# A change to a kernel

A Trainium2 kernel in raw Bass. Each change is traced through the code before it is run; then its result is given, and at the end why.

## The inputs

From the reference program:

~~~python
kernel_name = 'mk_adj_preln_d1_adj_r2_12b02e'
~~~

The reference program's inputs, by name, type and shape:

~~~text
x: float32 [8, 1024, 256]
adj: float32 [8, 1024, 1024]
L0_gnn_W1: float32 [512, 256]
L0_gnn_b1: float32 [512]
L0_gnn_gamma: float32 [512]
L0_gnn_beta: float32 [512]
L0_gnn_W2: float32 [256, 512]
L0_gnn_b2: float32 [256]
~~~

## The kernel

This version passes the check below. Parts that the changes do not touch are left out, as marked.

~~~python
from contextlib import ExitStack
import concourse.bass as bass
from concourse import mybir
ALU = mybir.AluOpType
ACT = mybir.ActivationFunctionType
RMAX = bass.bass_isa.ReduceOp.max
F32 = mybir.dt.float32
F16 = mybir.dt.float16
BF16 = mybir.dt.bfloat16
U32 = mybir.dt.uint32
P = 128
BANK = 512
HI, LO = 0, 1
H0_SCALE = 2.0 ** 8
PT_SCALE = 2.0 ** -7
W_SCALE = 2.0 ** 8
ZN_SCALE = 2.0 ** 4
XW_SCALE = 2.0 ** -7
BIAS_ROOM = 2.0 ** -8
# ... lines 20 to 23 left out
class Batch:
    def __init__(self, loop, offset):
        self.loop, self.offset, self.slot = loop, offset, offset % 2
    def next(self, k):
        return Batch(self.loop, self.offset + k)
    def index(self):
        return self.loop + self.offset
    def count(self, per_batch, more):
        return self.loop * per_batch + (self.offset * per_batch + more)
# ... lines 33 to 39 stand in the diff
    T = C // P
    DT = DIN // P
    HT_ = DH // P
    assert C == 1024 and T == 8 and DIN == DOUT == 256 and DH == BANK and N % 2 == 0 and N >= 4
    ONE = DIN
    LO_AT = DIN + 8
    HL = LO_AT + DIN
    GROUPS = 4
    GT = T // GROUPS
    QUARTERS = 4
    QT = T // QUARTERS
    X_STEPS, Z_STEPS, N_STEPS = 11, 11, 5
    EARLY_DEGREES = (3, 5)
# ... lines 53 to 59 stand in the diff
        def sb(name, shape, dt=F32):
            return ctx.enter_context(nc.sbuf_tensor(name, shape, dt))
        def sem(name):
            return ctx.enter_context(nc.semaphore(name))
        adj_in = sb("adj_in", [P, T, C])
        inc = sb("incidence", [P, 2, T, C], BF16)
        inc_t = sb("incidence_t", [P, 2, T, T, P], BF16)
        x_in = sb("x_in", [P, T, DIN])
        u = sb("h0_ring", [P, 2, GT, DIN])
        h0 = sb("h0_split", [P, T, HL], F16)
        res = sb("residual", [P, 2, T, DOUT])
# ... lines 71 to 80 left out
        b2_row = sb("b2_row", [P, DOUT])
        bw_row = sb("bias_w2_row", [P, DOUT])
# ... lines 83 to 85 left out
        x_ln = sb("x_ln", [P, 7, T])
        z_ln = sb("z_ln", [P, 7, T])
        deg = sb("node_degree", [P, T])
        dn_tmp = sb("dn_tmp", [P, 3, T])
        dn1 = sb("dn_conv1", [P, 2, T])
        dn2 = sb("dn_conv2", [P, 2, T])
# ... lines 92 to 102 stand in the diff
        beta_cols = zs[:, 0:2, :, :].rearrange("p r s h -> p (r s h)").bitcast(F32)[:, 0:HT_ * P].rearrange("p (t m) -> p t m", m=P)
        acc_ring = ctx.enter_context(nc.psum_tensor("acc", [P, RING, BANK], F32))
        def place(stage, b, i):
            first = isinstance(b.loop, int) and b.offset == 0
            opening = isinstance(b.loop, int) and b.offset < 2
# ... lines 108 to 127 stand in the diff
        x_loaded = sem("x_loaded")
        w_loaded = sem("w_loaded")
        adj_loaded = [sem(f"adj_loaded{q}") for q in range(QUARTERS)]
        x_first = sem("x_first")
        weights_loaded = sem("weights_loaded")
        w1_loaded = sem("w1_loaded")
        rows_loaded = sem("rows_loaded")
        stored = [sem(f"stored{q}") for q in range(QUARTERS)]
        ones_set = sem("ones_set")
        max_here = sem("max_here")
        max_all = sem("max_all")
        bias_step = sem("bias_step")
# ... lines 140 to 145 stand in the diff
        beta_ready = sem("beta_ready")
        gamma_w2 = sem("gamma_w2")
        bias_done = sem("bias_done")
        bias_read = sem("bias_read")
# ... lines 150 to 152 left out
        x_step = sem("x_step")
        u_ready = sem("u_ready")
        h0_hi = sem("h0_hi")
        h0_ready = sem("h0_ready")
        x_added = sem("x_added")
        res_ready = sem("res_ready")
        inc_ready = sem("inc_ready")
        deg_done = sem("deg_done")
        dn_step = sem("dn_step")
# ... lines 162 to 166 left out
        b_done = sem("b_done")
# ... lines 168 to 170 left out
        c_drained = sem("c_drained")
        z_relu = sem("z_relu")
        z_stat = sem("z_stat")
        z_step = sem("z_step")
        zs_hi = sem("zs_hi")
        zs_ready = sem("zs_ready")
# ... lines 177 to 186 left out
        def rows(ap, b):
            if isinstance(b.loop, int):
                part = ap[b.offset:b.offset + 1]
            else:
                part = ap[bass.ds(b.index(), 1)]
            return part.rearrange("b (p t) d -> p (b t) d", t=T)
        block = ctx.enter_context(nc.Block())
# ... lines 194 to 207 stand in the diff
                    first = adj[bass.ds(b.index(), 1), 0, :]
                sp.dma_start(edge_w[:, :], first.to_broadcast([P, C])).then_inc(w_loaded, 16)
            def transpose_inc(b, q):
                ts = slice(QT * q, QT * (q + 1))
                sp.dma_start_transpose(inc_t[:, b.slot, ts, :, :].rearrange("p a k c -> p (a k) c"),
                                       inc[:, b.slot, ts, :].rearrange("p a e -> p (a e)"))\
                    .then_inc(inc_t_ready[q], 16)
            def transpose_z(b, q):
                slot = QT * q % ZRING
                sp.dma_start_transpose(zt[:, QT * q:QT * (q + 1), :, :].rearrange("p a k c -> p (a k) c"),
                                       zs[:, slot:slot + QT, :, :].rearrange("p a b h -> p (a b h)"))\
                    .then_inc(zt_ready[q], 16)
# ... lines 220 to 222 left out
            def step(b, load=True, turn_h=True, turn_z=True):
                if turn_h:
                    load_edge_weights(b.next(2))
                for q in range(QUARTERS):
                    if turn_z:
                        sp.wait_ge(zs_ready, b.count(T, T + QT * (q + 1)))
                    if turn_h and q == QUARTERS - 1:
                        sp.wait_ge(inc_ready, b.count(QUARTERS, 3 * QUARTERS) * QT)
                    sp.wait_ge(out_ready, b.count(QUARTERS, q + 1) * QT)
# ... lines 232 to 234 left out
                if turn_h:
                    for q in range(QUARTERS):
                        transpose_inc(b.next(2), q)
                if load:
# ... lines 239 to 275 stand in the diff
            for n in range(N - 3):
                step(Batch(0, n))
            step(Batch(0, N - 3), load=False)
            step(Batch(0, N - 2), load=False, turn_h=False)
            step(Batch(0, N - 1), load=False, turn_h=False, turn_z=False)
            for q in range(QUARTERS):
                sp.wait_ge(stored[q], 16 * N)
# ... lines 283 to 324 stand in the diff
                b = Batch(0, 0)
                order = [(ct, et) for ct in range(CT_FIRST) for et in range(T)]
                order += [(ct, et) for et in range(T) for ct in range(CT_FIRST, T)]
                pe.wait_ge(ones_set, 1)
                for ct, et in order:
                    if et == 0:
                        pe.wait_ge(inc_ready, ct + 1)
                        pe.wait_ge(h0_ready, ct // GT + 1)
                    acc = bank("A", b, et)
                    cols = slice(P * et, P * (et + 1))
                    nc.tensor.matmul(acc[:, 0:ONE + 1], inc[:, b.slot, ct, cols], h0[:, ct, 0:ONE + 1],
                                     start=(ct == 0), stop=False)
                    last = nc.tensor.matmul(acc[:, 0:DIN], inc[:, b.slot, ct, cols], h0[:, ct, LO_AT:HL],
# ... lines 338 to 348 stand in the diff
                        for dt in range(DT):
                            acc = bank("B", b, 2 * half + dt)
                            for part in (HI, LO):
                                last = nc.tensor.matmul(acc[:, :], edge[:, et, part, P * dt:P * (dt + 1)],
                                                        inc_t[:, b.slot, 4 * half:4 * (half + 1), et, :],
# ... lines 354 to 376 stand in the diff
                    cols = slice(P * et, P * (et + 1))
                    for ct in range(T):
                        nc.tensor.matmul(acc[:, 0:ONE + 1], inc[:, b.slot, ct, cols], h0[:, ct, 0:ONE + 1],
                                         start=(ct == 0), stop=False)
                        last = nc.tensor.matmul(acc[:, 0:DIN], inc[:, b.slot, ct, cols], h0[:, ct, LO_AT:HL],
                                                start=False, stop=(ct == T - 1))
                    last.then_inc(a_done, 1)
            def stage_b(b):
                for j in range(4):
# ... lines 386 to 392 left out
                    for et in range(T):
                        if j == 0:
                            pe.wait_ge(t1_ready, b.count(T, et + 1))
                        for part in (HI, LO):
                            last = nc.tensor.matmul(acc[:, :], edge[:, et, part, P * dt:P * (dt + 1)],
                                                    inc_t[:, b.slot, 4 * half:4 * (half + 1), et, :],
                                                    start=(et == 0 and part == HI), stop=(et == T - 1 and part == LO))
                    last.then_inc(b_done, 1)
            def stage_c(b):
                if isinstance(b.loop, int) and b.offset == 0:
# ... lines 403 to 408 stand in the diff
                    k = 0
                    for dt in range(DT):
                        for left, right in ((HI, HI), (HI, LO), (LO, HI)):
                            last = nc.tensor.matmul(acc[:, :], pt[:, dt, left, P * t:P * (t + 1)],
                                                    w1s[:, dt, right, :], start=(k == 0), stop=(k == 3 * DT - 1))
                            k += 1
                    last.then_inc(c_done, 1)
# ... lines 416 to 452 left out
            def stage_f(b):
                final = isinstance(b.loop, int) and b.offset == N - 1
                for ct in range(T):
                    if final:
                        pe.wait_ge(t2_ready, b.count(T, ct + 1))
                    else:
                        pe.wait_ge(c_drained, b.next(1).count(T, ct + 1))
                    acc = bank("F", b, ct)
                    for et in range(T):
                        if ct == 0:
                            pe.wait_ge(t2_ready, b.count(T, et + 1))
                        for part in (HI, LO):
                            last = nc.tensor.matmul(acc[:, 0:DOUT], inc_t[:, b.slot, ct, et, :],
                                                    edge[:, et, part, :],
                                                    start=(et == 0 and part == HI), stop=(et == T - 1 and part == LO))
                    last.then_inc(f_done, 1)
# ... lines 469 to 475 stand in the diff
                stage_b(Batch(0, n + 1))
                stage_e(Batch(0, n))
                stage_c(Batch(0, n + 1))
# ... lines 479 to 489 left out
        def _(act):
            def copy(o, i, **kw):
                return nc.scalar.activation(o, i, ACT.Copy, **kw)
            def root_x(b):
                act.wait_ge(x_step, b.count(X_STEPS, 4))
                nc.scalar.activation(x_ln[:, 1, :], x_ln[:, 0, :], ACT.Sqrt).then_inc(x_step, 1)
            def h0_tiles(b, g):
                if g == 0:
# ... lines 498 to 516 stand in the diff
                        act.wait_ge(zt_ready[(t - ZRING) // QT], b.count(16, 16))
                    else:
                        wait_reuse(act, zt_ready[(t if t + ZRING >= T else t + ZRING) // QT], b.count(16, 0))
                by = dict(scale=z_ln[:, 4, t:t + 1], bias=z_ln[:, 6, t:t + 1])
                nc.scalar.activation(zs[:, t % ZRING, HI, :], z[:, t, :], ACT.Identity, **by)
                nc.scalar.activation(z[:, t, :], z[:, t, :], ACT.Identity, **by).then_inc(zs_hi, 1)
            def drain_b(b, j):
                act.wait_ge(b_done, b.count(4, j + 1))
                if j == 0:
                    wait_reuse(act, c_done, b.count(T, 0))
                dt, half = j % 2, j // 2
                copy(pt[:, dt, HI, BANK * half:BANK * (half + 1)], bank("B", b, j), scale=PT_SCALE).then_inc(pt_hi, 1)
# ... lines 529 to 545 left out
            def z_relu_tile(b, t):
                act.wait_ge(c_drained, b.count(T, t + 1))
                nc.scalar.activation(z[:, t, :], z[:, t, :], ACT.Relu).then_inc(z_relu, 1)
            def root_z(b):
                act.wait_ge(z_step, b.count(Z_STEPS, 4))
                nc.scalar.activation(z_ln[:, 1, :], z_ln[:, 0, :], ACT.Sqrt).then_inc(z_step, 1)
# ... lines 552 to 569 left out
            def t1_hi_part(b, et):
                act.wait_ge(be_step, b.count(4, 2 * (et // (T // 2)) + 2))
                copy(edge[:, et, HI, :], bank("A", b, et)[:, 0:DIN], scale=be[:, b.slot, et:et + 1]).then_inc(t1_hi, 1)
# ... lines 573 to 580 left out
            nc.scalar.activation(x_ln[:, 1, 0:T // 2], x_ln[:, 0, 0:T // 2], ACT.Sqrt).then_inc(x_half, 1)
            act.wait_ge(x_half, X_STEPS)
            for g in range(GROUPS // 2):
                relu_tiles(b0, g)
                h0_hi_part(b0, g)
            act.wait_ge(x_step, 4)
            nc.scalar.activation(x_ln[:, 1, T // 2:T], x_ln[:, 0, T // 2:T], ACT.Sqrt).then_inc(x_step, 1)
            act.wait_ge(x_step, X_STEPS)
# ... lines 589 to 633 stand in the diff
                phase_b(Batch(0, n + 1), Batch(0, n + 2))
                phase_e(Batch(0, n))
                phase_c(Batch(0, n + 1))
# ... lines 637 to 644 left out
        def _(dve):
# ... lines 646 to 660 left out
            def inverse_root(ln, step_sem, b, steps, scale, ts=slice(0, T)):
# ... lines 662 to 671 left out
                V.tensor_tensor(rstd, tmp, y, ALU.mult).then_inc(step_sem, 1)
                dve.wait_ge(step_sem, b.count(steps, 10))
                V.scalar_tensor_tensor(out=ln[:, 6, ts], in0=ln[:, 5, ts], scalar=-1.0, in1=rstd, op0=ALU.mult,
                                       op1=ALU.mult).then_inc(step_sem, 1)
            def x_stats(b):
                dve.wait_ge(x_loaded, b.count(16, 16))
                for t in range(T):
                    V.bn_stats(stat[:, t, :], x_in[:, t, :]).then_inc(x_stat, 1)
                variance(x_ln, x_stat, x_step, b, X_STEPS, DIN)
# ... lines 681 to 687 stand in the diff
                if q == 0:
                    wait_reuse(dve, e_done, b.count(T, -T))
                for ct in range(QT * q, QT * (q + 1)):
                    V.tensor_scalar(inc[:, b.slot, ct, :], adj_in[:, ct, :], 0.0, None,
                                    ALU.not_equal).then_inc(inc_ready, 1)
            def degree(b, ct):
                if ct == 0:
                    dve.wait_ge(w_loaded, b.count(16, 16))
                    dve.wait_ge(inc_ready, b.count(T, T))
                wait_reuse(dve, deg_done, b.count(T, ct))
                V.scalar_tensor_tensor(out=junk[:, :], in0=inc[:, b.slot, ct, :], scalar=1.0, in1=edge_w[:, :],
                                       op0=ALU.mult, op1=ALU.mult,
                                       accum_out=deg[:, ct:ct + 1]).then_inc(deg_done, 1)
            def node_inverse(b):
                dve.wait_ge(deg_done, b.count(T, T))
                V.tensor_scalar(dn_tmp[:, 0, :], deg[:, :], LEAST, None, ALU.max).then_inc(dn_step, 1)
                dve.wait_ge(dn_step, b.count(N_STEPS, 1))
                V.reciprocal(dn_tmp[:, 1, :], dn_tmp[:, 0, :]).then_inc(dn_step, 1)
                dve.wait_ge(dn_step, b.count(N_STEPS, 2))
# ... lines 707 to 712 stand in the diff
            def second_degree_factor(b):
                V.tensor_scalar(dn2[:, b.slot, :], dn_tmp[:, 2, :], wr[:, 5:6], None, ALU.mult).then_inc(dn_step, 1)
            def b_lo(b, j):
                dve.wait_ge(pt_hi, b.count(4, j + 1))
                dt, half = j % 2, j // 2
                cols = slice(BANK * half, BANK * (half + 1))
                V.scalar_tensor_tensor(out=pt[:, dt, LO, cols], in0=bank("B", b, j), scalar=PT_SCALE,
                                       in1=pt[:, dt, HI, cols], op0=ALU.mult, op1=ALU.subtract).then_inc(pt_ready, 1)
# ... lines 721 to 741 left out
            def drain_c(b, t):
                dve.wait_ge(c_done, b.count(T, t + 1))
                V.scalar_tensor_tensor(out=z[:, t, :], in0=bank("C", b, t)[:, :], scalar=dn1[:, b.slot, t:t + 1],
                                       in1=b1_row[:, :], op0=ALU.mult, op1=ALU.add).then_inc(c_drained, 1)
            def z_stats(b, t):
                dve.wait_ge(z_relu, b.count(T, t + 1))
                V.bn_stats(stat[:, t, :], z[:, t, :]).then_inc(z_stat, 1)
# ... lines 749 to 758 left out
            def z_lo(b, t):
                dve.wait_ge(zs_hi, b.count(T, t + 1))
                V.tensor_tensor(zs[:, t % ZRING, LO, :], z[:, t, :], zs[:, t % ZRING, HI, :],
                                ALU.subtract).then_inc(zs_ready, 1)
# ... lines 763 to 806 left out
            def edge_inverse(b, half):
                hs = slice(T // 2 * half, T // 2 * (half + 1))
                dve.wait_ge(a_done, b.count(T, T // 2 * (half + 1)))
                V.tensor_scalar(be_cnt[:, hs], counts(b, half), 1.0, None, ALU.max).then_inc(be_step, 1)
                dve.wait_ge(be_step, b.count(4, 2 * half + 1))
                V.reciprocal(be[:, b.slot, hs], be_cnt[:, hs]).then_inc(be_step, 1)
            def t1_lo_part(b, et):
                dve.wait_ge(t1_hi, b.count(T, et + 1))
                V.scalar_tensor_tensor(out=edge[:, et, LO, :], in0=bank("A", b, et)[:, 0:DIN],
                                       scalar=be[:, b.slot, et:et + 1], in1=edge[:, et, HI, :],
                                       op0=ALU.mult, op1=ALU.subtract).then_inc(t1_ready, 1)
            def phase_a(b, bz):
                for et in range(T):
                    if et % (T // 2) == 0:
                        edge_inverse(b, et // (T // 2))
# ... lines 822 to 832 stand in the diff
                                ALU.bitwise_and).then_inc(step_sem, 1)
                dve.wait_ge(step_sem, 2)
                V.reciprocal(wr[:, i:i + 1], wp[:, i:i + 1]).then_inc(step_sem, 1)
                V.tensor_scalar(wr[:, 4 + i:5 + i], wp[:, i:i + 1], power, None, ALU.mult).then_inc(step_sem, 1)
                dve.wait_ge(step_sem, 4)
                V.tensor_scalar(wr[:, 2 + i:3 + i], wr[:, i:i + 1], W_SCALE, None, ALU.mult).then_inc(step_sem, 1)
            b0, nxt = Batch(0, 0), Batch(0, 1)
            lower, upper = slice(0, T // 2), slice(T // 2, T)
            dve.wait_ge(x_first, 16)
            for t in range(T // 2):
                V.bn_stats(stat[:, t, :], x_in[:, t, :]).then_inc(x_stat, 1)
            variance(x_ln, x_stat, x_half, b0, X_STEPS, DIN, lower)
            dve.wait_ge(x_loaded, 16)
            for t in range(T // 2, T):
                V.bn_stats(stat[:, t, :], x_in[:, t, :]).then_inc(x_stat, 1)
# ... lines 848 to 930 stand in the diff
                phase_e(Batch(0, n), Batch(0, n + 1))
                phase_c(Batch(0, n + 1))
# ... lines 933 to 945 left out
def kernel(x, adj, L0_gnn_W1, L0_gnn_b1, L0_gnn_gamma, L0_gnn_beta, L0_gnn_W2, L0_gnn_b2):
    import numpy as np
    import concourse.bacc as bacc
    from concourse.bass_utils import run_bass_kernel_spmd as run
# ... lines 950 to 955 stand in the diff
        "beta": np.ascontiguousarray(np.transpose(np.reshape(L0_gnn_beta, (-1, P)))),
        "w2t": np.ascontiguousarray(np.transpose(L0_gnn_W2)),
        "b2": np.ascontiguousarray(np.reshape(L0_gnn_b2, (1, -1))),
# ... lines 959 to 965 left out
~~~

## The check

Each version is built for the chip and then run in the instruction-level simulator with its race detector on. The run must end, and the outputs must be finite and agree with the reference within bounds. A version can fail by a data race, a semaphore race, a deadlock, NaN or inf, wrong values, a read of memory that it has not written, or a refusal by the build. The simulator fills memory that was never written with NaN and refuses most reads of bytes that still belong to an earlier tile. The race detector takes semaphore waits and drains, with what follows from them, as order. Queue order serves between TensorE's matmuls and transposes, except in the row-tile case below; on another engine it does not order a compute instruction's write after an earlier compute instruction's read, whatever the distance. It also counts as data races, when nothing orders them, two engines on one PSUM bank and 32-partition quadrant, reads included; two matmuls from different row tiles of one tiling mode into one bank and quadrant; and two Pool instructions in which different Q7 cores both read or both write the same 16 partitions, the cores being counted from each operand's start partition. A wait on an engine's compute instruction covers its earlier compute instructions. Most reads of SBUF or PSUM bytes last written under another tensor's name are refused, padding included.

## Change 1, to the kernel above

~~~diff
--- before.py
+++ after.py
@@ -33,7 +33,7 @@
 def wait_reuse(eng, sem, value):
     if not (isinstance(value, int) and value <= 0):
         eng.wait_ge(sem, value)
-def hypergraph_block(nc, x, adj, w1t, b1, gamma, beta, w2t, b2, out):
+def hypergraph_block(nc, x, adj, first_weights, w1t, b1, gamma, beta, w2t, b2, out):
     N, C, DIN = x.shape
     DH = w1t.shape[1]
     DOUT = w2t.shape[1]
@@ -53,7 +53,8 @@
     Z_BEHIND = 2
     ZRING = 6
     RING = 8
-    BIAS_BANK = (2 * T + 4) % 8
+    BIAS_BANK, DEGREE_BANK = 7, 6
+    WPARTS = 3
     CT_FIRST = 6
     PER_BATCH = 5 * T + 4
     with ExitStack() as ctx:
@@ -92,11 +93,14 @@
         be_cnt = sb("edge_count", [P, T])
         be = sb("edge_inverse", [P, 2, T])
         gb = sb("gamma_beta", [P, 2, HT_])
+        w_col = sb("first_weight_columns", [P, WPARTS, T])
+        w_part = sb("first_weight_parts", [P, T, WPARTS], BF16)
         wm = sb("weight_max", [P, 4])
         wall = sb("weight_max_all", [P, 2])
         wp = sb("weight_power", [P, 2])
         wr = sb("weight_factor", [P, 6])
         w1f = z[:, 0:2, :]
+        u_first = z[:, T // 2:T, :].rearrange("p a (k d) -> p (a k) d", d=DIN)
         spare = xw[:, :, :, :].rearrange("p t s o -> p (t s o)").bitcast(F32)
         w2f = spare[:, 0:HT_ * DOUT].rearrange("p (h o) -> p h o", o=DOUT)
         gf = spare[:, HT_ * DOUT:2 * HT_ * DOUT].rearrange("p (h o) -> p h o", o=DOUT)
@@ -108,20 +112,24 @@
             last = isinstance(b.loop, int) and b.offset == N - 1
             k = b.offset
             if stage == "A":
-                at = (0, 3 * T)[k] if opening else 8 * T + 4 + PER_BATCH * (k - 2)
+                at = (0, 2 * T + 4)[k] if opening else 8 * T + PER_BATCH * (k - 2)
             elif stage == "B":
-                at = T if first else 5 * T + PER_BATCH * (k - 1)
+                at = T if first else 4 * T + 4 + PER_BATCH * (k - 1)
             elif stage == "C":
-                at = T + 4 if first else 6 * T + 4 + PER_BATCH * (k - 1)
+                at = T + 4 if first else 6 * T + PER_BATCH * (k - 1)
             elif stage == "D":
-                at = 4 * T + PER_BATCH * k - (T if last else 0)
+                at = 3 * T + 4 + PER_BATCH * k - (T if last else 0)
             elif stage == "E":
-                at = 5 * T + 4 + PER_BATCH * k - (T + 4 if last else 0)
+                at = 5 * T + PER_BATCH * k - (T + 4 if last else 0)
             else:
-                at = 7 * T + 4 + PER_BATCH * k - (2 * T + 4 if last else 0)
+                at = 7 * T + PER_BATCH * k - (2 * T + 4 if last else 0)
             return (at + i) % RING
         def bank(stage, b, i):
             return acc_ring[:, place(stage, b, i), :]
+        def u_tile(b, t):
+            return u_first[:, t, :] if b.offset == 0 else u[:, t // GT % 2, t % GT, :]
+        def u_group(b, g):
+            return u_first[:, GT * g:GT * (g + 1), :] if b.offset == 0 else u[:, g % 2, :, :]
         def counts(b, half):
             at = place("A", b, T // 2 * half)
             return acc_ring[:, at:at + T // 2, ONE]
@@ -140,6 +148,11 @@
         w1_scale = sem("w1_scale")
         w2_scale = sem("w2_scale")
         x_half = sem("x_half")
+        z_half = sem("z_half")
+        col_loaded = sem("col_loaded")
+        col_step = sem("col_step")
+        first_degree = sem("first_degree")
+        deg_read = sem("deg_read")
         b2_loaded = sem("b2_loaded")
         res_base = sem("res_base")
         w2_loaded = sem("w2_loaded")
@@ -194,14 +207,18 @@
         @block.sync
         def _(sp):
             def load_x(b):
-                wait_reuse(sp, res_ready, b.count(T, 0))
+                if b.offset == 1:
+                    sp.wait_ge(x_added, T)
+                else:
+                    wait_reuse(sp, res_ready, b.count(T, 0))
                 sp.dma_start(x_in[:, :, :], rows(x, b)).then_inc(x_loaded, 16)
             def load_adj(b, q):
                 wait_reuse(sp, inc_ready, b.count(T, QT * (q + 1) - T))
                 sp.dma_start(adj_in[:, QT * q:QT * (q + 1), :],
                              rows(adj, b)[:, QT * q:QT * (q + 1), :]).then_inc(adj_loaded[q], 16)
             def load_edge_weights(b):
-                wait_reuse(sp, deg_done, b.count(T, 0))
+                if b.offset > 1:
+                    sp.wait_ge(deg_done, b.count(T, 0))
                 if isinstance(b.loop, int):
                     first = adj[b.offset:b.offset + 1, 0, :]
                 else:
@@ -239,37 +256,40 @@
                     load_x(b.next(3))
                     for q in range(QUARTERS):
                         load_adj(b.next(3), q)
-            x_rows = rows(x, Batch(0, 0))
+            b0, nxt = Batch(0, 0), Batch(0, 1)
+            x_rows = rows(x, b0)
             sp.dma_start(x_in[:, 0:T // 2, :], x_rows[:, 0:T // 2, :]).then_inc(x_first, 16)
             sp.dma_start(x_in[:, T // 2:T, :], x_rows[:, T // 2:T, :]).then_inc(x_loaded, 16)
+            for q in range(QUARTERS):
+                load_adj(b0, q)
+            sp.dma_start(gb[:, 1, :], beta).then_inc(weights_loaded, 16)
+            sp.dma_start(gb[:, 0, :], gamma).then_inc(weights_loaded, 16)
+            sp.dma_start(w_col[:, 0, :], first_weights).then_inc(col_loaded, 16)
+            sp.dma_start(w1f, w1t.rearrange("(t p) h -> p t h", p=P)).then_inc(w1_loaded, 16)
+            sp.dma_start(w2f, w2t.rearrange("(t p) o -> p t o", p=P)).then_inc(w2_loaded, 16)
             sp.dma_start(b2_row[:, :], b2.to_broadcast([P, DOUT])).then_inc(b2_loaded, 16)
-            for q in range(QUARTERS - 1):
-                load_adj(Batch(0, 0), q)
-            load_edge_weights(Batch(0, 0))
-            load_adj(Batch(0, 0), QUARTERS - 1)
             for q in range(2):
                 sp.wait_ge(inc_ready, QT * (q + 1))
-                transpose_inc(Batch(0, 0), q)
-            sp.dma_start(w1f, w1t.rearrange("(t p) h -> p t h", p=P)).then_inc(w1_loaded, 16)
+                transpose_inc(b0, q)
+            load_x(nxt)
             for q in range(2, QUARTERS):
                 sp.wait_ge(inc_ready, QT * (q + 1))
-                transpose_inc(Batch(0, 0), q)
-            load_x(Batch(0, 1))
+                transpose_inc(b0, q)
+            for q in range(QUARTERS):
+                load_adj(nxt, q)
             sp.dma_start(b1_row[:, :], b1.to_broadcast([P, DH])).then_inc(rows_loaded, 16)
-            sp.dma_start(gb[:, 1, :], beta).then_inc(weights_loaded, 16)
-            sp.dma_start(gb[:, 0, :], gamma).then_inc(weights_loaded, 16)
-            load_adj(Batch(0, 1), 0)
-            load_adj(Batch(0, 1), 1)
-            sp.dma_start(w2f, w2t.rearrange("(t p) o -> p t o", p=P)).then_inc(w2_loaded, 16)
-            load_adj(Batch(0, 1), 2)
-            load_adj(Batch(0, 1), 3)
-            load_edge_weights(Batch(0, 1))
-            for q in range(QUARTERS):
+            load_edge_weights(nxt)
+            for q in range(QUARTERS - 1):
                 sp.wait_ge(inc_ready, T + QT * (q + 1))
-                transpose_inc(Batch(0, 1), q)
-            for q in range(QUARTERS):
+                transpose_inc(nxt, q)
+            for q in range(2):
                 sp.wait_ge(zs_ready, QT * (q + 1))
-                transpose_z(Batch(0, 0), q)
+                transpose_z(b0, q)
+            sp.wait_ge(inc_ready, 2 * T)
+            transpose_inc(nxt, QUARTERS - 1)
+            for q in range(2, QUARTERS):
+                sp.wait_ge(zs_ready, QT * (q + 1))
+                transpose_z(b0, q)
             load_x(Batch(0, 2))
             for q in range(QUARTERS):
                 load_adj(Batch(0, 2), q)
@@ -283,42 +303,37 @@
         @block.gpsimd
         def _(pool):
             nc.gpsimd.memset(h0[:, :, ONE:ONE + 1], 1.0).then_inc(ones_set, 1)
-            def first_residual(b):
-                pool.wait_ge(b2_loaded, 16)
-                pool.wait_ge(x_loaded, b.count(16, 16))
-                for t in range(T):
-                    nc.gpsimd.tensor_tensor(res[:, b.slot, t, :], x_in[:, t, :], b2_row[:, :],
-                                            ALU.add).then_inc(res_base, 1)
-                pool.wait_ge(res_base, b.count(T, T))
+            def add_h0(b):
                 for t in range(T):
                     pool.wait_ge(u_ready, b.count(T, t + 1))
-                    part = res[:, b.slot, t, :]
-                    nc.gpsimd.tensor_tensor(part, part, u[:, t // GT % 2, t % GT, :], ALU.add).then_inc(x_added, 1)
+                    nc.gpsimd.tensor_tensor(x_in[:, t, :], x_in[:, t, :], u_tile(b, t), ALU.add).then_inc(x_added, 1)
                 pool.wait_ge(x_added, b.count(T, T))
-                pool.sem_inc(res_ready, T)
-            def residual(b):
-                for t in range(T):
-                    pool.wait_ge(u_ready, b.count(T, t + 1))
-                    nc.gpsimd.tensor_tensor(x_in[:, t, :], x_in[:, t, :], u[:, t // GT % 2, t % GT, :],
-                                            ALU.add).then_inc(x_added, 1)
-                pool.wait_ge(x_added, b.count(T, T))
+            def add_b2(b):
                 for t in range(T):
                     if t % QT == 0:
-                        pool.wait_ge(stored[t // QT], b.count(16, -16))
+                        wait_reuse(pool, stored[t // QT], b.count(16, -16))
                     nc.gpsimd.tensor_tensor(res[:, b.slot, t, :], x_in[:, t, :], b2_row[:, :],
                                             ALU.add).then_inc(res_ready, 1)
-            first_residual(Batch(0, 0))
+            b0, nxt = Batch(0, 0), Batch(0, 1)
+            pool.wait_ge(inc_ready, T)
+            pool.wait_ge(u_ready, T)
+            for t in range(T):
+                nc.gpsimd.tensor_tensor(res[:, 0, t, :], x_in[:, t, :], u_tile(b0, t), ALU.add).then_inc(x_added, 1)
             pool.wait_ge(max_here, 1)
-            nc.gpsimd.partition_all_reduce(wall[:, 0:1], wm[:, 0:1], P, RMAX).then_inc(max_all, 1)
+            nc.gpsimd.partition_all_reduce(wall[:, 0:2], wm[:, 0:2], P, RMAX).then_inc(max_all, 1)
+            pool.wait_ge(x_added, T)
+            pool.wait_ge(b2_loaded, 16)
+            for t in range(T):
+                nc.gpsimd.tensor_tensor(res[:, 0, t, :], res[:, 0, t, :], b2_row[:, :], ALU.add).then_inc(res_ready, 1)
             pool.wait_ge(w_hi, 1)
             nc.gpsimd.tensor_tensor(w1s[:, :, LO, :], w1f, w1s[:, :, HI, :], ALU.subtract).then_inc(w_ready, 1)
-            first_residual(Batch(0, 1))
-            pool.wait_ge(max_here, 2)
-            nc.gpsimd.partition_all_reduce(wall[:, 1:2], wm[:, 1:2], P, RMAX).then_inc(max_all, 1)
+            add_h0(nxt)
             pool.wait_ge(w_hi, 2)
             nc.gpsimd.tensor_tensor(w2s[:, :, LO, :], gf, w2s[:, :, HI, :], ALU.subtract).then_inc(w_ready, 1)
+            add_b2(nxt)
             for n in range(N - 2):
-                residual(Batch(0, n + 2))
+                add_h0(Batch(0, n + 2))
+                add_b2(Batch(0, n + 2))
         @block.tensor
         def _(pe):
             def first_stage_a():
@@ -338,11 +353,30 @@
                                             start=False, stop=(ct == T - 1))
                     if ct == T - 1:
                         last.then_inc(a_done, 1)
+            def bias_times_w2():
+                pe.wait_ge(beta_ready, 1)
+                pe.wait_ge(w2_loaded, 16)
+                for ht in range(HT_):
+                    last = nc.tensor.matmul(acc_ring[:, BIAS_BANK, 0:DOUT], beta_cols[:, ht, :], w2f[:, ht, :],
+                                            start=(ht == 0), stop=(ht == HT_ - 1))
+                last.then_inc(bias_done, 1)
+            def first_degrees():
+                pe.wait_ge(col_step, 5)
+                for ct in range(T):
+                    for et in range(T):
+                        last = nc.tensor.matmul(acc_ring[:, DEGREE_BANK, WPARTS * ct:WPARTS * (ct + 1)],
+                                                inc_t[:, 0, ct, et, :], w_part[:, et, :],
+                                                start=(et == 0), stop=(et == T - 1))
+                last.then_inc(first_degree, 1)
             def first_stage_b():
                 b = Batch(0, 0)
                 for half in range(2):
+                    if half == 1:
+                        bias_times_w2()
                     for q in (2 * half, 2 * half + 1):
                         pe.wait_ge(inc_t_ready[q], 16)
+                    if half == 1:
+                        first_degrees()
                     for et in range(T):
                         if half == 0:
                             pe.wait_ge(t1_ready, max(et + 1, 2))
@@ -354,23 +388,13 @@
                                                         start=(et == 0 and part == HI), stop=(et == T - 1 and part == LO))
                             if et == T - 1:
                                 last.then_inc(b_done, 1)
-            def bias_times_w2():
-                pe.wait_ge(beta_ready, 1)
-                pe.wait_ge(w2_loaded, 16)
-                pe.wait_ge(c_drained, 1)
-                for ht in range(HT_):
-                    last = nc.tensor.matmul(acc_ring[:, BIAS_BANK, 0:DOUT], beta_cols[:, ht, :], w2f[:, ht, :],
-                                            start=(ht == 0), stop=(ht == HT_ - 1))
-                last.then_inc(bias_done, 1)
             def stage_a(b):
                 opening = isinstance(b.loop, int) and b.offset < 2
                 pe.wait_ge(inc_ready, b.count(T, T))
                 pe.wait_ge(h0_ready, b.count(GROUPS, GROUPS))
                 for et in range(T):
                     if opening:
-                        pe.wait_ge(c_drained, min(et + 5, T))
-                        if et == 4:
-                            pe.wait_ge(bias_read, 1)
+                        pe.wait_ge(c_drained, et + 1)
                     else:
                         pe.wait_ge(out_ready, b.next(-2).count(T, et + 1))
                     acc = bank("A", b, et)
@@ -403,6 +427,10 @@
                     pe.wait_ge(w_ready, 1)
                 for t in range(T):
                     pe.wait_ge(pt_ready, b.count(4, 2 * (t // 4 + 1)))
+                    if isinstance(b.loop, int) and b.offset == 0 and place("C", b, t) == DEGREE_BANK:
+                        pe.wait_ge(deg_read, 1)
+                    if isinstance(b.loop, int) and b.offset == 0 and place("C", b, t) == BIAS_BANK:
+                        pe.wait_ge(bias_read, 1)
                     if not (isinstance(b.loop, int) and b.offset == 0):
                         pe.wait_ge(t2_ready, b.next(-1).count(T, t + 1))
                     acc = bank("C", b, t)
@@ -469,7 +497,6 @@
             first_stage_a()
             first_stage_b()
             stage_c(Batch(0, 0))
-            bias_times_w2()
             stage_a(Batch(0, 1))
             for n in range(N - 2):
                 stage_d(Batch(0, n))
@@ -498,19 +525,22 @@
                     act.wait_ge(x_step, b.count(X_STEPS, X_STEPS))
                 relu_tiles(b, g)
             def relu_tiles(b, g):
-                wait_reuse(act, x_added, b.count(T, GT * (g - 1)))
-                wait_reuse(act, h0_ready, b.count(GROUPS, g - 1))
+                if b.offset > 0:
+                    act.wait_ge(x_added, b.count(T, GT * (g - 1)))
+                    act.wait_ge(h0_ready, b.count(GROUPS, g - 1))
                 for i in range(GT):
                     t = GT * g + i
-                    nc.scalar.activation(u[:, g % 2, i, :], x_in[:, t, :], ACT.Relu, scale=x_ln[:, 4, t:t + 1],
+                    nc.scalar.activation(u_tile(b, t), x_in[:, t, :], ACT.Relu, scale=x_ln[:, 4, t:t + 1],
                                          bias=x_ln[:, 6, t:t + 1]).then_inc(u_ready, 1)
             def h0_hi_part(b, g):
                 act.wait_ge(u_ready, b.count(T, GT * (g + 1)))
                 if g == 0:
                     wait_reuse(act, a_done, b.count(T, 0))
-                copy(h0[:, GT * g:GT * (g + 1), 0:DIN], u[:, g % 2, :, :], scale=H0_SCALE).then_inc(h0_hi, 1)
+                copy(h0[:, GT * g:GT * (g + 1), 0:DIN], u_group(b, g), scale=H0_SCALE).then_inc(h0_hi, 1)
             def z_split(b, t):
-                if t == 0:
+                if t == 0 and b.offset == 0:
+                    act.wait_ge(z_half, Z_STEPS)
+                elif t == (T // 2 if b.offset == 0 else 0):
                     act.wait_ge(z_step, b.count(Z_STEPS, Z_STEPS))
                 if t % QT == 0:
                     if t >= ZRING:
@@ -589,45 +619,44 @@
             for g in range(GROUPS // 2, GROUPS):
                 relu_tiles(b0, g)
                 h0_hi_part(b0, g)
+            act.wait_ge(weights_loaded, 32)
+            act.wait_ge(w2_loaded, 16)
+            for ht in range(HT_):
+                last = copy(gf[:, ht, :], w2f[:, ht, :], scale=gb[:, 0, ht:ht + 1])
+            last.then_inc(gamma_w2, 1)
             for et in range(T):
                 t1_hi_part(b0, et)
             act.wait_ge(w1_scale, 5)
             copy(w1s[:, :, HI, :], w1f, scale=wr[:, 2:3])
             copy(w1f, w1f, scale=wr[:, 2:3]).then_inc(w_hi, 1)
+            root_x(b1_)
             drain_b(b0, 0)
             drain_b(b0, 1)
-            drain_b(b0, 2)
-            drain_b(b0, 3)
-            root_x(b1_)
-            h0_tiles(b1_, 0)
-            h0_hi_part(b1_, 0)
-            h0_tiles(b1_, 1)
-            h0_hi_part(b1_, 1)
-            h0_tiles(b1_, 2)
-            h0_hi_part(b1_, 2)
-            z_relu_tile(b0, 0)
-            z_relu_tile(b0, 1)
-            z_relu_tile(b0, 2)
-            h0_tiles(b1_, 3)
-            h0_hi_part(b1_, 3)
-            for t in range(3, T):
-                z_relu_tile(b0, t)
-            root_z(b0)
-            act.wait_ge(weights_loaded, 32)
-            act.wait_ge(w2_loaded, 16)
-            for ht in range(HT_):
-                last = copy(gf[:, ht, :], w2f[:, ht, :], scale=gb[:, 0, ht:ht + 1])
-            last.then_inc(gamma_w2, 1)
-            act.wait_ge(bias_done, 1)
-            act.wait_ge(b_done, 4)
-            z_split(b0, 0)
-            z_split(b0, 1)
+            for g in range(GROUPS):
+                h0_tiles(b1_, g)
+                h0_hi_part(b1_, g)
             act.wait_ge(w2_scale, 5)
             copy(w2s[:, :, HI, :], gf, scale=wr[:, 3:4])
             copy(gf, gf, scale=wr[:, 3:4]).then_inc(w_hi, 1)
-            for t in range(T):
-                if t >= 2:
-                    z_split(b0, t)
+            drain_b(b0, 2)
+            drain_b(b0, 3)
+            for t in range(T // 2 + 1):
+                z_relu_tile(b0, t)
+            act.wait_ge(z_half, 4)
+            nc.scalar.activation(z_ln[:, 1, 0:T // 2], z_ln[:, 0, 0:T // 2], ACT.Sqrt).then_inc(z_half, 1)
+            for t in range(T // 2 + 1, T):
+                z_relu_tile(b0, t)
+            z_split(b0, 0)
+            z_split(b0, 1)
+            act.wait_ge(z_step, 4)
+            nc.scalar.activation(z_ln[:, 1, T // 2:T], z_ln[:, 0, T // 2:T], ACT.Sqrt).then_inc(z_step, 1)
+            z_split(b0, 2)
+            z_split(b0, 3)
+            t1_hi_part(b1_, 0)
+            for t in range(T // 2, T):
+                z_split(b0, t)
+                t1_hi_part(b1_, t - T // 2 + 1)
+            for t in range(T // 2 + 1, T):
                 t1_hi_part(b1_, t)
             for n in range(N - 2):
                 phase_d(Batch(0, n))
@@ -681,7 +710,7 @@
             def h0_lo(b, g):
                 dve.wait_ge(h0_hi, b.count(GROUPS, g + 1))
                 ts = slice(GT * g, GT * (g + 1))
-                V.scalar_tensor_tensor(out=h0[:, ts, LO_AT:HL], in0=u[:, g % 2, :, :], scalar=H0_SCALE,
+                V.scalar_tensor_tensor(out=h0[:, ts, LO_AT:HL], in0=u_group(b, g), scalar=H0_SCALE,
                                        in1=h0[:, ts, 0:DIN], op0=ALU.mult, op1=ALU.subtract).then_inc(h0_ready, 1)
             def incidence(b, q):
                 dve.wait_ge(adj_loaded[q], b.count(16, 16))
@@ -707,6 +736,8 @@
                 V.scalar_tensor_tensor(out=dn_tmp[:, 2, :], in0=deg[:, :], scalar=0.0, in1=dn_tmp[:, 1, :],
                                        op0=ALU.is_gt, op1=ALU.mult).then_inc(dn_step, 1)
                 dve.wait_ge(dn_step, b.count(N_STEPS, 3))
+                if b.offset == 0:
+                    dve.wait_ge(w1_scale, 5)
                 V.tensor_scalar(dn1[:, b.slot, :], dn_tmp[:, 2, :], wr[:, 4:5], None, ALU.mult).then_inc(dn_step, 1)
                 if b.offset > 0:
                     second_degree_factor(b)
@@ -822,11 +853,20 @@
                     if et < Z_BEHIND:
                         z_lo(bz, T - Z_BEHIND + et)
                     t1_lo_part(b, et)
+            def split_weights():
+                dve.wait_ge(col_loaded, 16)
+                V.tensor_copy(w_part[:, :, 0], w_col[:, 0, :]).then_inc(col_step, 1)
+                for k in range(1, WPARTS):
+                    dve.wait_ge(col_step, 2 * k - 1)
+                    V.tensor_tensor(w_col[:, k, :], w_col[:, k - 1, :], w_part[:, :, k - 1],
+                                    ALU.subtract).then_inc(col_step, 1)
+                    dve.wait_ge(col_step, 2 * k)
+                    V.tensor_copy(w_part[:, :, k], w_col[:, k, :]).then_inc(col_step, 1)
             def largest(i, src):
                 return V.tensor_reduce(wm[:, i:i + 1], src, mybir.AxisListType.XY, ALU.max,
                                        apply_absolute_value=True)
             def factor(i, step_sem, power):
-                dve.wait_ge(max_all, i + 1)
+                dve.wait_ge(max_all, 1)
                 V.tensor_scalar(wall[:, i:i + 1], wall[:, i:i + 1], TINY, None, ALU.max).then_inc(step_sem, 1)
                 dve.wait_ge(step_sem, 1)
                 V.tensor_scalar(wp[:, i:i + 1].bitcast(U32), wall[:, i:i + 1].bitcast(U32), EXPONENT, None,
@@ -848,83 +888,99 @@
                 if t == T // 2 + 1:
                     inverse_root(x_ln, x_half, b0, X_STEPS, 1.0, lower)
             incidence(b0, 0)
+            h0_lo(b0, 0)
             variance(x_ln, x_stat, x_step, b0, X_STEPS, DIN, upper)
-            h0_lo(b0, 0)
+            h0_lo(b0, 1)
             inverse_root(x_ln, x_step, b0, X_STEPS, 1.0, upper)
-            h0_lo(b0, 1)
             incidence(b0, 1)
             h0_lo(b0, 2)
             incidence(b0, 2)
             h0_lo(b0, 3)
             incidence(b0, 3)
-            for ct in range(4):
-                degree(b0, ct)
+            split_weights()
+            dve.wait_ge(weights_loaded, 32)
+            for ht in range(HT_):
+                last = V.tensor_copy(beta_cols[:, ht, :], gb[:, 1, ht:ht + 1].to_broadcast([P, P]))
+            last.then_inc(beta_ready, 1)
+            dve.wait_ge(w1_loaded, 16)
+            largest(0, w1f)
+            dve.wait_ge(gamma_w2, 1)
+            largest(1, gf).then_inc(max_here, 1)
+            factor(0, w1_scale, 1.0 / (H0_SCALE * PT_SCALE * W_SCALE))
             for half in range(2):
                 edge_inverse(b0, half)
                 for et in range(T // 2 * half, T // 2 * (half + 1)):
                     t1_lo_part(b0, et)
-            dve.wait_ge(w1_loaded, 16)
-            largest(0, w1f).then_inc(max_here, 1)
-            degree(b0, 4)
-            degree(b0, 5)
-            factor(0, w1_scale, 1.0 / (H0_SCALE * PT_SCALE * W_SCALE))
+            x_stats(nxt)
+            inverse_root(x_ln, x_step, nxt, X_STEPS, 1.0)
             b_lo(b0, 0)
             b_lo(b0, 1)
-            degree(b0, 6)
-            degree(b0, 7)
-            dve.wait_ge(w1_scale, 5)
-            node_inverse(b0)
-            b_lo(b0, 2)
-            b_lo(b0, 3)
-            x_stats(nxt)
-            inverse_root(x_ln, x_step, nxt, X_STEPS, 1.0)
-            dve.wait_ge(weights_loaded, 32)
-            for ht in range(HT_):
-                last = V.tensor_copy(beta_cols[:, ht, :], gb[:, 1, ht:ht + 1].to_broadcast([P, P]))
-            last.then_inc(beta_ready, 1)
-            dve.wait_ge(rows_loaded, 16)
-            dve.wait_ge(dn_step, N_STEPS - 1)
-            drain_c(b0, 0)
+            dve.wait_ge(bias_done, 1)
+            largest(2, acc_ring[:, BIAS_BANK:BIAS_BANK + 1, 0:DOUT]).then_inc(bias_step, 1)
+            V.tensor_copy(bw_row[:, :], acc_ring[:, BIAS_BANK, 0:DOUT]).then_inc(bias_read, 1)
+            dve.wait_ge(bias_step, 1)
+            V.scalar_tensor_tensor(out=wall[:, 1:2], in0=wm[:, 2:3], scalar=BIAS_ROOM, in1=wall[:, 1:2],
+                                   op0=ALU.mult, op1=ALU.max).then_inc(bias_step, 1)
+            dve.wait_ge(bias_step, 2)
+            factor(1, w2_scale, 1.0 / (ZN_SCALE * W_SCALE * XW_SCALE))
             incidence(nxt, 0)
             h0_lo(nxt, 0)
             h0_lo(nxt, 1)
-            drain_c(b0, 1)
+            dve.wait_ge(first_degree, 1)
+            V.tensor_reduce(deg[:, :], acc_ring[:, DEGREE_BANK, 0:WPARTS * T].rearrange("p (t k) -> p t k", k=WPARTS),
+                            mybir.AxisListType.X, ALU.add).then_inc(deg_done, T)
+            dve.wait_ge(deg_done, T)
+            dve.sem_inc(deg_read, 1)
+            node_inverse(b0)
             incidence(nxt, 1)
-            drain_c(b0, 2)
             h0_lo(nxt, 2)
-            drain_c(b0, 3)
-            incidence(nxt, 2)
-            drain_c(b0, 4)
-            h0_lo(nxt, 3)
-            drain_c(b0, 5)
-            incidence(nxt, 3)
-            drain_c(b0, 6)
-            drain_c(b0, 7)
-            for t in range(T):
-                z_stats(b0, t)
-            variance(z_ln, z_stat, z_step, b0, Z_STEPS, DH)
-            dve.wait_ge(bias_done, 1)
-            largest(2, acc_ring[:, BIAS_BANK:BIAS_BANK + 1, 0:DOUT])
-            V.tensor_copy(bw_row[:, :], acc_ring[:, BIAS_BANK, 0:DOUT]).then_inc(bias_read, 1)
-            inverse_root(z_ln, z_step, b0, Z_STEPS, ZN_SCALE)
-            dve.wait_ge(gamma_w2, 1)
-            largest(1, gf).then_inc(bias_step, 1)
-            dve.wait_ge(bias_step, 1)
-            V.scalar_tensor_tensor(out=wm[:, 1:2], in0=wm[:, 2:3], scalar=BIAS_ROOM, in1=wm[:, 1:2],
-                                   op0=ALU.mult, op1=ALU.max).then_inc(max_here, 1)
-            z_lo(b0, 0)
-            z_lo(b0, 1)
-            factor(1, w2_scale, 1.0 / (ZN_SCALE * W_SCALE * XW_SCALE))
             dve.wait_ge(w2_scale, 5)
+            dve.wait_ge(bias_read, 1)
             V.tensor_scalar(bw_row[:, :], bw_row[:, :], wr[:, 1:2], ZN_SCALE * W_SCALE * XW_SCALE,
                             ALU.mult, ALU.mult).then_inc(bias_step, 1)
             second_degree_factor(b0)
-            for t in range(T):
-                if t % (T // 2) == 0:
-                    edge_inverse(nxt, t // (T // 2))
-                if t >= 2:
-                    z_lo(b0, t)
-                t1_lo_part(nxt, t)
+            incidence(nxt, 2)
+            h0_lo(nxt, 3)
+            b_lo(b0, 2)
+            b_lo(b0, 3)
+            dve.wait_ge(rows_loaded, 16)
+            dve.wait_ge(dn_step, N_STEPS)
+            dve.wait_ge(x_added, T)
+            drain_c(b0, 0)
+            drain_c(b0, 1)
+            z_stats(b0, 0)
+            drain_c(b0, 2)
+            incidence(nxt, 3)
+            drain_c(b0, 3)
+            z_stats(b0, 1)
+            drain_c(b0, 4)
+            z_stats(b0, 2)
+            z_stats(b0, 3)
+            drain_c(b0, 5)
+            variance(z_ln, z_stat, z_half, b0, Z_STEPS, DH, lower)
+            drain_c(b0, 6)
+            z_stats(b0, 4)
+            inverse_root(z_ln, z_half, b0, Z_STEPS, ZN_SCALE, lower)
+            drain_c(b0, 7)
+            z_stats(b0, 5)
+            z_stats(b0, 6)
+            z_stats(b0, 7)
+            variance(z_ln, z_stat, z_step, b0, Z_STEPS, DH, upper)
+            z_lo(b0, 0)
+            z_lo(b0, 1)
+            inverse_root(z_ln, z_step, b0, Z_STEPS, ZN_SCALE, upper)
+            z_lo(b0, 2)
+            z_lo(b0, 3)
+            edge_inverse(nxt, 0)
+            t1_lo_part(nxt, 0)
+            for t in range(T // 2, T):
+                et = t - T // 2 + 1
+                z_lo(b0, t)
+                if et == T // 2:
+                    edge_inverse(nxt, 1)
+                t1_lo_part(nxt, et)
+            for et in range(T // 2 + 1, T):
+                t1_lo_part(nxt, et)
             for n in range(N - 2):
                 phase_d(Batch(0, n), Batch(0, n + 1))
                 phase_b(Batch(0, n + 1), Batch(0, n + 2))
@@ -950,6 +1006,7 @@
     arrays = {
         "x": np.ascontiguousarray(x),
         "adj": np.ascontiguousarray(adj),
+        "first_weights": np.ascontiguousarray(np.transpose(np.reshape(np.asarray(adj)[0, 0, :], (-1, P)))),
         "w1t": np.ascontiguousarray(np.transpose(L0_gnn_W1)),
         "b1": np.ascontiguousarray(np.reshape(L0_gnn_b1, (1, -1))),
         "gamma": np.ascontiguousarray(np.transpose(np.reshape(L0_gnn_gamma, (-1, P)))),
~~~

### Trace

1. The hunks in order.
   - Signature: gains `first_weights`.
   - Constants: `BIAS_BANK, DEGREE_BANK = 7, 6`, `WPARTS = 3`.
   - Buffers: `w_col`, `w_part`, and `u_first` over `z[:, 4:8]`.
   - `place`: new offsets; `u_tile` and `u_group` added.
   - Semaphores: `z_half`, `col_loaded`, `col_step`, `first_degree`, `deg_read`.
   - SP: `load_x` waits `x_added` for batch 1; `load_edge_weights` waits only for offset above 1; the opening is reordered, and `load_edge_weights(Batch(0, 0))` is gone.
   - Pool: `first_residual`/`residual` become `add_h0`/`add_b2`; one all-reduce covers two columns.
   - PE: `first_degrees` added, `bias_times_w2` moved into `first_stage_b`, new bank waits in `stage_a` and `stage_c`.
   - ACT: opening reordered; `z_half` serves the first half of z.
   - DVE: `split_weights` added, all `degree(b0, ct)` calls removed, `deg` taken from PSUM, opening reordered.
   - Host: `first_weights` array.

2. Do the banks of the opening clash? A of batch 0 takes 0..7, B takes (8+i)%8 = 0..3, C takes (12+i)%8 = 4,5,6,7,0,1,2,3, and A of batch 1 takes (20+i)%8, the same sequence as C. Bias in bank 7 and degree in bank 6 are written after half 0 of B, whose last et waited `t1_ready` 8, so A's banks are read out. C at t=2 (bank 6) waits `deg_read`, and t=3 (bank 7) waits `bias_read`. C at t=4 (bank 0) waits `pt_ready` 4. A of batch 1 at et waits `c_drained, et + 1`, the same bank. No clash.

3. Is the degree matmul right? `w_col[p, t]` = w[128t+p], and `inc_t[:, 0, ct, et, :]` has edge 128·et+p on the partitions, as stage B uses it. Each ct has eight matmuls into columns 3ct..3ct+2; its `start` clears the bank's bits but not the data of finished groups, as the Trainium skill's PSUM page says, and no earlier group is still open. `col_step` goes 1 (copy), 2, 3, 4, 5, and PE waits 5. `inc_t_ready` is waited for q=0,1 in half 0 and q=2,3 before `first_degrees`. The values are sound.

4. Is `u_first` overwritten early? It lies in z tiles 4..7. `drain_c(b0, 4)` writes tile 4 after `dve.wait_ge(x_added, T)`, so Pool has read it. ACT's copies are covered by `h0_hi`, which DVE waited in `h0_lo`. DVE's own reads are covered through `h0_ready`: PE waited it before `a_done`, which DVE waited in `edge_inverse`. `w1f` in tiles 0,1 is read by Pool and ACT before `w_ready`, on which stage C waits. Ordered.

5. Does `beta_cols` in `zs` survive until PE reads it? `z_split(b0, 0)` waits `z_half` 11. DVE gives all of those steps but ACT's own Sqrt after `dve.wait_ge(bias_done, 1)`. The removed ACT wait on `bias_done` is replaced by this chain.

6. Can the opening stall before batch 1? Pool needs `inc_ready` 8 and `u_ready` 8, both from work that waits on no Pool result but `ones_set`, from Pool's opening memset. `max_here` needs `gamma_w2`, hence only gamma and w2 loads that SP issues without a wait on Pool. `load_x(nxt)` waits `x_added` 8, after which SP turns quarters 2 and 3 for `first_degrees`. DVE reaches `first_degree` after `b_lo` 0,1, which need half 0 only. ACT's `h0_tiles(b1_, 2)` waits `x_added` 10; Pool gets there after `w_hi` 1, which ACT issued earlier. No cycle here.

7. Does x ordering hold? `load_x(nxt)` at `x_added` 8 follows Pool's reads, and those follow ACT's `u_ready`. `load_x(Batch(0, 2))` waits `res_ready` 16, given by batch 0's eight and `add_b2(nxt)`'s eight. The counts agree.

8. Do the `deg_done` counts agree? Batch 0's reduce does `.then_inc(deg_done, T)`, giving 8, the same as eight `degree` calls. `node_inverse(b0)` waits 8. A batch 1 `degree(b, ct)` waits `b.count(T, ct)` = 8+ct, which holds. Whether an increment of 8 on a vector instruction is accepted by the builder the printed lines do not show; the skill's overview gives 1 as the usual compute increment.

9. Do the `w_loaded` counts agree? The only printed increment is in `load_edge_weights`: `sp.dma_start(edge_w[:, :], ...).then_inc(w_loaded, 16)`. Before the change the opening called it for batch 0 (16) and batch 1 (32). After the change it is called only as `load_edge_weights(nxt)`, so `w_loaded` is 16 once batch 1's row has landed. The consumer, `degree`, stands between the hunks at 681 and 707 and is unchanged:
   `if ct == 0: dve.wait_ge(w_loaded, b.count(16, 16))`.
   For batch 1, `count` gives 0 + (1·16 + 16) = 32. So batch 1's first degree needs two loads, and one has been made.

10. Could the next load supply the missing 16? It is `load_edge_weights(b.next(2))` in `step(Batch(0, 0))`, for batch 2. Offset 2 exceeds 1, so it runs `sp.wait_ge(deg_done, b.count(T, 0))` = 16 first. `deg_done` stands at 8 from the reduce; the other 8 come from batch 1's `degree` calls on DVE, which stand behind `w_loaded` 32. SP waits for DVE and DVE waits for SP: a cycle. The `degree` calls for batch 1 lie in left-out phase lines, but `node_inverse` needs `deg_done` 16 for that batch, and the batch 2 load itself waits for it. Even without those calls SP would stop at 16. Lines 220 to 222 are left out too, but they stand between `transpose_z` and `step`; nothing printed indicates a second `w_loaded` increment.

11. Is anything met earlier? `stat` is rewritten by `x_stats(nxt)` and `z_stats` only after waits on `x_step` inside `inverse_root`. `wall[:, 1:2]` is written by DVE after `max_all` 1 and `bias_step` 1. Pool's read of both `wm` columns waits `max_here`, raised by the second reduce, which covers the first. The `z_split` reads of `z_ln` wait `z_half` 11 for t=0 and `z_step` 11 for t=4. `edge` of batch 1 is written after `a_done` of batch 1, later on PE than stage B of batch 0. No race is found before the stall.

12. Weighing: the opening's banks, aliases and orders close. The certain fault on every schedule is the count of step 9, with the cycle of step 10. A refused increment of 8 is only a possibility. The forecast is that the run stops in batch 1's degrees with DVE at `w_loaded` 32 and SP at `deg_done` 16.

Verdict before the run: it deadlocks (chance of passing: 5 in 100).

### Result

The version deadlocked.

~~~text
DeadlockException: Deadlock detected!
simulate(): machine quiescent with 17 timeline(s) still parked — deadlock:
  core 0 I-111: parked on SemWait { wait: SyncWait { sync_type: semaphore, id: 143, ant_name: Some("deg_done"), wait_mode: sem_ge_imm, wait_value: Some(16), wait_reg: None }, receive_overhead_ns: 0 }
  core 0 I-1235: parked on SemWait { wait: SyncWait { sync_type: semaphore, id: 168, ant_name: Some("xf_ready"), wait_mode: sem_ge_imm, wait_value: Some(5), wait_reg: None }, receive_overhead_ns: 12 }
  core 0 I-381: parked on SemWait { wait: SyncWait { sync_type: semaphore, id: 137, ant_name: Some("u_ready"), wait_mode: sem_ge_imm, wait_value: Some(17), wait_reg: None }, receive_overhead_ns: 35 }
  core 0 I-6204: parked on SemWait { wait: SyncWait { sync_type: semaphore, id: 168, ant_name: Some("xf_ready"), wait_mode: sem_ge_imm, wait_value: Some(5), wait_reg: None }, receive_overhead_ns: 8 }
[cut]
~~~

## Trying a fix

Steps 9 and 10 found it. The message's I-111, parked on `deg_done` 16, is the batch 2 weight load; DVE's wait for `w_loaded` 32 likely lies in the cut part. `degree` must count one load fewer, because batch 0 no longer needs one.

~~~diff
--- before.py
+++ after.py
@@ -722,5 +722,5 @@
             def degree(b, ct):
                 if ct == 0:
-                    dve.wait_ge(w_loaded, b.count(16, 16))
+                    dve.wait_ge(w_loaded, b.count(16, 0))
                     dve.wait_ge(inc_ready, b.count(T, T))
                 wait_reuse(dve, deg_done, b.count(T, ct))
~~~

Batch 1 now waits for 16 and batch 2 for 32, which match loads made only from batch 1 on. Each load of batch 2 or later still follows all reads of the row before it through `deg_done`, so `edge_w` and the semaphore stay ordered. The increment of 8 got through the build. The remaining risk is a fault later in the run that the stall hid, perhaps in left-out phase lines; a pass is likely. Chance of passing: 88 in 100.

The patched version passed the check.

The pass confirms that the count in `degree` was the fault and that no other fault the check sees lay behind the stall; the patched version was not run on a chip. The patch cures the fault and gives up nothing: the change keeps batch 0's degrees in PSUM. The printed code shows no other wait on `w_loaded` to mend. That DVE's wait lay in the cut part was a guess, marked likely.

## Why change 1 failed

The rule is in the code: a cumulative wait must be reachable by the increments that can come before it. Before the change, the opening loaded the row for batch 0 as well, so batch 1's count in `degree` was reached without any load that depends on that batch.

A chip would hang too, since the hang page of the Trainium skill names unsatisfiable waits as a cause; not run there.

The trace in hindsight. The forecast was right. Steps 9 and 10 decided it, and both hold against the result and the patched version's pass.

Step 6 is too narrow in "hence only gamma and w2 loads": on DVE `max_here` also stands behind `dve.wait_ge(w1_loaded, 16)`, `col_loaded` and the incidence work, though none of these waits on Pool beyond `ones_set`, from its opening memset. Step 11's claim about `stat` rests on `variance`, whose body is left out and which likely is what reads `stat`. The waits on `x_step` in `inverse_root` stand after that call and before the rewrites of `stat`, which fits the claim.

Steps 9 and 10 leaned on left-out lines for the place of batch 1's `degree` calls and for `w_loaded` having no other increment. The result and the pass fit both. Step 8's doubt is settled: the build accepted the increment of 8.

To carry over. When a change removes one load from a counted series, recompute every cumulative wait on that semaphore, including those in unchanged helpers, and check whether the next increment itself waits on that consumer.
